# A change to a kernel

A Trainium2 kernel in raw Bass. Each change is traced through the code before it is run; then its result is given, and at the end why.

## The inputs

From the reference program:

~~~python
kernel_name = 'mk_sandwich_d1_jaxref_r4_a33b64'
~~~

The reference program's inputs, by name, type and shape:

~~~text
L0_attn_x: float32 [2, 1024, 512]
L0_attn_Wq: float32 [512, 512]
L0_attn_Wk: float32 [512, 512]
L0_attn_Wv: float32 [512, 512]
L0_attn_Wb: float32 [512, 16]
L0_attn_Wo: float32 [512, 512]
L0_attn_conv_q: float32 [4]
L0_attn_conv_k: float32 [4]
L0_attn_conv_v: float32 [4]
L0_attn_onorm_w: float32 [32]
L0_ffn_router_w: float32 [32, 512]
L0_ffn_e_bias: float32 [32]
L0_ffn_W_gate: float32 [32, 512, 256]
L0_ffn_W_up: float32 [32, 512, 256]
L0_ffn_W_down: float32 [32, 256, 512]
L0_ffn_shared_gate: float32 [512, 512]
L0_ffn_shared_up: float32 [512, 512]
L0_ffn_shared_down: float32 [512, 512]
~~~

## The kernel

This version passes the check below. Parts that the changes do not touch are left out, as marked.

~~~python
from contextlib import ExitStack
import concourse.bass as bass
from concourse import mybir
F32 = mybir.dt.float32
BF16 = mybir.dt.bfloat16
I32 = mybir.dt.int32
U32 = mybir.dt.uint32
ALU = mybir.AluOpType
ACT = mybir.ActivationFunctionType
AX_X = mybir.AxisListType.X
P = 128
B, SEQ, D = 2, 1024, 512
H, DK = 16, 32
TT = 128
STEPS = SEQ // TT
KT = D // P
CT = H * DK // P
HT = P // DK
CH = 32
HB = CH // 2
J = TT // CH
COLS = B * TT
I8 = CT * B
G = I8 * J
TAPS = 4
HALO = TAPS - 1
NE, EI = 32, 256
NG, EG = 8, 4
TOPG, TOPK = 3, 4
SCALE = 2.5
NT = B * STEPS
NTOK = B * SEQ
CAP = -(-5 * NTOK // (4 * NE))
FF = 512
FT = FF // P
LN_EPS, L2_EPS, RMS_EPS = 1e-5, 1e-6, 1e-5
SMALL = 1 + 1 + HT + 3 + 4
RING = 6
PIECES = dict(X=1, H=1, O=1, G=4, P=12, W=8, E=8, F=8, V=4, Y=4)
BANKS = dict(X=2, H=2, O=2, G=4, P=6, W=2, E=2, F=2, V=1, Y=1)
FILL = ["BXRWW", "WWW", "WWW", "PP", "GPP", "GFF", "GFF", "GFF", "FF", "HP", "P", "PP", "VVVV", "YY", "YY", "PPPPOEEEEEEEE"]
FILLS = {0: ["BGGGGXPPPPPPPPPPPP"], STEPS + 1: ["RWWWWWWWWFFFFFFFFVVVVYYYYH"], STEPS + 2: ["REEEEEEEEFFFFFFFFVVVVYYYY"]}
def step_of(body, section):
    if section in "XP":
        return body + 1
    if section in "BG":
        return body
    if section == "O":
        return body - 1
    if section in "WH" or (section == "E" and body < STEPS + 2):
        return body - 2
    return body - 3
def pieces_of(body):
    done = dict.fromkeys("BRXHOGPWEFVY", 0)
    slots = []
    for letters in FILLS.get(body, FILL):
        slot = []
        for c in letters:
            if 0 <= step_of(body, c) < STEPS and not (body == STEPS + 1 and c == "E"):
                slot.append((c, step_of(body, c), done[c]))
                done[c] += 1
        slots.append(slot)
    return slots
def all_jobs():
    order = [("X", 0, n) for n in range(BANKS["X"])] + [("P", 0, n) for n in range(BANKS["P"])]
    for body in range(STEPS + 3):
        for slot in pieces_of(body):
            for c, step, n in slot:
                if c in "BR":
                    continue
                if PIECES[c] == 1:
                    order += [(c, step, b) for b in range(BANKS[c])]
                elif n % (PIECES[c] // BANKS[c]) == 0:
                    order.append((c, step, n // (PIECES[c] // BANKS[c])))
    return {job: n for n, job in enumerate(order)}
JOBS = all_jobs()
class Ring:
    def __init__(self, banks, filled, freed):
        self.banks, self.filled, self.freed = banks, filled, freed
    def bank(self, *job):
        return self.banks[JOBS[job] % RING]
    def wait_free(self, pe, *job):
        if JOBS[job] >= RING:
            pe.wait_ge(self.freed[JOBS[job] % RING], JOBS[job] // RING)
    def wait_full(self, eng, *job):
        eng.wait_ge(self.filled[JOBS[job] % RING], JOBS[job] // RING + 1)
    def full(self, *job):
        return self.filled[JOBS[job] % RING]
    def free(self, *job):
        return self.freed[JOBS[job] % RING]
def step_part(nc, ctx, dram, shared):
    def sb(name, shape, dt=F32):
        return ctx.enter_context(nc.sbuf_tensor(name, shape, dt))
    def sem(name):
        return ctx.enter_context(nc.semaphore(name))
    (x, Wq, Wk, Wv, Wb, Wo, conv_q, conv_k, conv_v, onorm_w, router_w, e_bias,
     s_gate, s_up, s_down, x2_d, h_d, acc_d, side_d, beta_d) = dram
    wring, ident, eps_ln, iota_e = shared["wring"], shared["ident"], shared["eps_ln"], shared["iota_e"]
    before, ones, slots_i, spare, tile_1, token = (shared[n] for n in ("before", "ones", "slots_i", "spare", "tile_1", "token"))
    route_m, route_w, route_k = shared["route_m"], shared["route_w"], shared["route_k"]
    wqkv = wring[:, :].rearrange("p (s k n) -> p s k n", s=3, k=KT)
    wb = sb("wb", [P, KT, H])
    wb_h = sb("wb_h", [P, KT, H])
    wo = sb("wo", [P, CT, D])
    wr = sb("wr", [P, KT, 4 * NE])
    sg_w = sb("sg_w", [P, KT, FF])
    su_w = sb("su_w", [P, KT, FF])
    sd_w = sb("sd_w", [P, FT, D])
    taps = sb("taps", [P, 3, TAPS])
    onw = sb("onw", [P, 1])
    ebias = sb("ebias", [P, NE])
    headsm = sb("headsm", [P, P])
    upto = sb("upto", [P, CH])
    eps_l2 = sb("eps_l2", [P, 1])
    eps_rms = sb("eps_rms", [P, 1])
    iota_g = sb("iota_g", [P, NG])
    x_in = sb("x_in", [P, B, D])
    x_res = sb("x_res", [P, B, D])
    stats = sb("stats", [P, B, 6])
    mv = sb("mv", [P, 3, B, 2])
    rs = sb("rs", [P, 3, B])
    shift = sb("shift", [P, 3, B])
    xnT = sb("xnT", [P, KT, COLS])
    pre = sb("pre", [P, 3, I8, HALO + TT])
    cv = sb("cv", [P, 3, I8, TT])
    sig = sb("sig", [P, 3, I8 * TT])
    b16 = sb("b16", [H, COLS])
    beta = sb("beta", [P, CH])
    kqs = [sb(f"kq{n}", [P, G, 2, CH]) for n in range(2)]
    q_sq = sb("q_sq", [P, I8 * TT])
    k_tok = sb("k_tok", [P, G, DK])
    v_toks = [sb(f"v_tok{n}", [P, G, DK]) for n in range(2)]
    ksum = sb("ksum", [P, CH])
    weight = sb("weight", [P, CH])
    knorm = sb("knorm", [P, CH])
    knorm_tok = sb("knorm_tok", [P, G])
    prod = sig[:, 0:2, :].rearrange("p a t -> p (a t)")
    first_cols = sig[:, 2, 0:HB * HB].rearrange("p (c j) -> p c j", c=HB)
    mid_cols = sig[:, 2, HB * HB:2 * HB * HB].rearrange("p (c j) -> p c j", c=HB)
    inv_pad = sb("inv_pad", [P, 2, HB * (CH + 1)])
    inv = inv_pad[:, :, :].rearrange("p a r -> p (a r)")[:, 0:CH * CH].rearrange("p (j k) -> p j k", k=CH)
    inv_diag = inv_pad[:, :, 0:HB * CH].rearrange("p a (j k) -> p a j k", k=CH)[:, :, :, 0:HB]
    inv_ones = inv_pad[:, :, :].rearrange("p a (j r) -> p (a j) r", r=CH + 1)[:, :, 0:1]
    invT = sb("invT", [P, G, CH])
    grams = sb("grams", [P, 3, G, CH])
    resid = sb("resid", [P, I8, DK])
    unew = sb("unew", [P, I8, DK])
    state = [sb(f"state{n}", [P, I8, DK]) for n in range(2)]
    o_ch = sb("o_ch", [P, I8, TT])
    o_r = sb("o_r", [P, I8 * TT])
    x2 = sb("x2", [P, B, D])
    h = sb("h", [P, B, D])
    hT = sb("hT", [P, KT, COLS])
    sh_h = sb("sh_h", [P, FT, COLS])
    acc_sb = sb("acc_sb", [P, B, D])
    score = sb("score", [P, B, NE])
    sc = sb("sc", [P, B, NE])
    grp = sb("grp", [P, 4, B, NG, 2])
    gs = sb("gs", [P, B, NG])
    top = sb("top", [P, B, 2, 8])
    topi = sb("topi", [P, B, 2, 8], U32)
# ... lines 162 to 168 left out
    banks = [ctx.enter_context(nc.psum_tensor(f"bank{n}", [P, 512], F32)) for n in range(8)]
# ... lines 170 to 228 left out
    def quad(n):
        return slice(DK * n, DK * n + DK)
# ... lines 231 to 249 left out
        def load_x(s):
            sp.wait_ge(xnT_ready, 2 * s)
            sp.dma_start(x_in[:, :, :], x.rearrange("b (t p) d -> t p b d", p=TT)[s]).then_inc(x_loaded, 16)
        def load_residual(s):
            sp.dma_start(x_res[:, :, :], x.rearrange("b (t p) d -> t p b d", p=TT)[s]).then_inc(xres_loaded, 16)
        def rows(s):
            sp.wait_ge(h_ready, s + 1)
            sp.dma_start(x2_d.rearrange("(b t p) d -> t p b d", p=TT, b=B)[s], x2[:, :, :]).then_inc(rows_out, 16)
            sp.dma_start(h_d[0:NTOK, :].rearrange("(b t p) d -> t p b d", p=TT, b=B)[s], h[:, :, :]).then_inc(rows_out, 16)
        def shared_out(s):
            sp.wait_ge(acc_ready, s + 1)
            sp.dma_start(acc_d[0:NTOK, :].rearrange("(b t p) d -> t p b d", p=TT, b=B)[s], acc_sb[:, :, :]).then_inc(acc_out, 16)
# ... lines 262 to 264 left out
        def move_beta(s):
            sp.wait_ge(beta_ready, s + 1)
            if s > 0:
                sp.wait_ge(beta_in, 16 * s)
            sp.dma_start(beta_d[:, :], b16[:, :]).then_inc(beta_out, 16)
            sp.wait_ge(beta_out, 16 * (s + 1))
            if s > 0:
                sp.wait_ge(weight_done, s)
            sp.dma_start(beta[:, :], beta_d.rearrange("h (g c) -> (h g) c", c=CH)).then_inc(beta_in, 16)
# ... lines 274 to 319 left out
        def alone(ins):
            made[0] += 1
            ins.then_inc(consts_go, 1)
            pool.wait_ge(consts_go, made[0])
# ... lines 324 to 334 left out
    def _(pe):
# ... lines 336 to 346 left out
        def betas(s):
            pe.wait_ge(small_in, 16 * SMALL)
            pe.wait_ge(heads_ready, 1)
            pe.wait_ge(xnT_ready, 2 * (s + 1))
            if s > 1:
                pe.wait_ge(o_out, J * (s - 1))
            for kt in range(KT):
                m = te.matmul(ps_c[1][0:H, COLS:2 * COLS], wb_h[:, kt, :], xnT[:, kt, :], start=(kt == 0), stop=(kt == KT - 1))
            m.then_inc(beta_done, 1)
# ... lines 356 to 368 left out
        def gram(s, j):
# ... lines 370 to 377 left out
            m.then_inc(ring.full("G", s, j), 1)
        def core(s, fill):
            kq, gram_q = kqs[s % 2], 1 + s % 2
            for j in range(J):
# ... lines 382 to 417 left out
        def output_squares(s):
            pe.wait_ge(sums_ready, s + 1)
            for half in range(2):
                ring.wait_free(pe, "O", s, half)
                bank = ring.bank("O", s, half)
                for c in range(2):
                    cols = slice((2 * half + c) * COLS, (2 * half + c + 1) * COLS)
                    m = te.matmul(bank[:, c * COLS:(c + 1) * COLS], headsm[:, :], o_r[:, cols], start=True, stop=True)
                m.then_inc(ring.full("O", s, half), 1)
        def out_proj(s, b, ct):
            if ct == 0:
                pe.wait_ge(on_ready, s + 1)
                pe.wait_ge(wo_scaled, 1)
                ring.wait_free(pe, "W", s, b)
            bank = ring.bank("W", s, b)
            m = te.matmul(bank[:, :], o_ch[:, ct * B + b, :], wo[:, ct, :], start=(ct == 0), stop=(ct == CT - 1))
            if ct == CT - 1:
                m.then_inc(ring.full("W", s, b), 1)
# ... lines 436 to 445 left out
        def router(s):
            pe.wait_ge(hT_ready, 2 * (s + 1))
            pe.wait_ge(beta_ready, min(s + 4, STEPS))
            pe.wait_ge(o_out, J * min(s + 2, STEPS))
            for b in range(B):
                for kt in range(KT):
                    m = te.matmul(ps_c[1][:, b * P:(b + 1) * P], hT[:, kt, b * TT:(b + 1) * TT], wr[:, kt, :], start=(kt == 0), stop=(kt == KT - 1))
            m.then_inc(score_done, 1)
# ... lines 454 to 466 left out
        def shared_down(s, section, ft):
            b = "VY".index(section)
            if ft == 0:
                pe.wait_ge(hid_ready, s + 1)
                ring.wait_free(pe, section, s, 0)
            bank = ring.bank(section, s, 0)
            m = te.matmul(bank[:, :], sh_h[:, ft, b * TT:(b + 1) * TT], sd_w[:, ft, :], start=(ft == 0), stop=(ft == FT - 1))
            if ft == FT - 1:
                m.then_inc(ring.full(section, s, 0), 1)
# ... lines 476 to 506 left out
        for body in range(STEPS + 3):
            if 0 <= body - 1 < STEPS:
                core(body - 1, fill_for(body))
            else:
                fill_for(body)(0)
    @block.scalar
    def _(act):
# ... lines 514 to 516 left out
        def link(ins):
            Steps.count += 1
            ins.then_inc(act_step, 1)
            act.wait_ge(act_step, Steps.count)
        def end_steps():
            act.sem_clear(act_step)
            Steps.count = 0
        def rstd(n, s):
            act.wait_ge(stats_ready[n], s + 1)
            link(sc_e.activation(rs[:, n, :], mv[:, n, :, 1], ACT.Ln, bias=eps_ln[:, 0:1]))
            sc_e.activation(rs[:, n, :], rs[:, n, :], ACT.Exp, scale=-0.5).then_inc(rs_ready[n], 1)
        def sigmoid(dst, src, done=None):
            link(sc_e.activation(dst, src, ACT.Exp, scale=-1.0))
            link(sc_e.activation(dst, dst, ACT.Ln, bias=1.0))
            return sc_e.activation(dst, dst, ACT.Exp, scale=-1.0)
        def release(*job):
            act.sem_inc(ring.free(*job), 1)
        def take_x(s):
            for n in range(2):
                ring.wait_full(act, "X", s, n)
                link(sc_e.activation(xnT[:, 2 * n:2 * n + 2, :], ring.bank("X", s, n)[:, :].rearrange("p (k c) -> p k c", k=2), ACT.Copy))
                release("X", s, n)
                act.sem_inc(xnT_ready, 1)
        def take_beta(s):
            act.wait_ge(beta_done, s + 1)
            if s > 0:
                act.wait_ge(beta_out, 16 * s)
            link(sc_e.activation(b16[:, :], ps_c[1][0:H, COLS:2 * COLS], ACT.Exp, scale=-1.0))
            link(sc_e.activation(b16[:, :], b16[:, :], ACT.Ln, bias=1.0))
            sc_e.activation(b16[:, :], b16[:, :], ACT.Exp, scale=-1.0).then_inc(beta_ready, 1)
        def take_projection(s, n):
            a, half = n // 2, n % 2
            w = (1, 0, 2)[a]
            if s > 0 and half == 0:
                act.wait_ge(halo_done, 3 * (s - 1) + a + 1)
                if w == 2:
                    act.wait_ge(v_turned, s)
                else:
                    act.wait_ge(kq_ready, 2 * s)
            ring.wait_full(act, "P", s, n)
            bank = ring.bank("P", s, n)[:, :].rearrange("p (i t) -> p i t", t=TT)
            sc_e.activation(pre[:, w, 4 * half:4 * half + 4, HALO:], bank, ACT.Copy)
            link(sc_e.activation(cv[:, w, 4 * half:4 * half + 4, :], bank, ACT.Copy, scale=taps[:, w, TAPS - 1:TAPS]))
            release("P", s, n)
            if half == 1:
                act.sem_inc(pre_ready[w], 1)
        def silu_factor(s, w):
            act.wait_ge(conv_done[w], s + 1)
            slot = (1, 0, 2)[w]
            sigmoid(sig[:, slot, :], cv[:, w, :, :].rearrange("p i t -> p (i t)")).then_inc(sig_ready[w], 1)
        def square_q(s):
            act.wait_ge(kq_ready, 2 * (s + 1))
            sc_e.activation(q_sq[:, :].rearrange("p (g c) -> p g c", c=CH), kqs[s % 2][:, :, 1, :], ACT.Square).then_inc(qsq_ready, 1)
        def key_norms(s):
            act.wait_ge(ksum_ready, s + 1)
            link(sc_e.activation(knorm[:, :], ksum[:, :], ACT.Ln))
            sc_e.activation(knorm[:, :], knorm[:, :], ACT.Exp, scale=0.5).then_inc(knorm_ready, 1)
        def take_new(s, j):
            act.wait_ge(solved, J * s + j + 1)
            sc_e.activation(unew[:, :, :], ps_c[(j + 1) % 2][:, 0:256].rearrange("p (i d) -> p i d", d=DK), ACT.Copy).then_inc(unew_ready, 1)
        def take_output(s, j):
            act.wait_ge(o_done, J * s + j + 1)
            link(sc_e.activation(o_ch[:, :, j * CH:(j + 1) * CH], ps_c[j % 2][:, :].rearrange("p (i a c) -> p i a c", a=2, c=CH)[:, :, 1, :], ACT.Copy))
            act.sem_inc(o_out, 1)
        def square_output():
            sc_e.activation(o_r[:, :], o_ch[:, :, :].rearrange("p i t -> p (i t)"), ACT.Square).then_inc(osq_ready, 1)
        def output_norm(s):
            ring.wait_full(act, "O", s, 1)
            for half in range(2):
                part = o_r[:, half * 512:(half + 1) * 512]
                ring.wait_full(act, "O", s, half)
                link(sc_e.activation(part, ring.bank("O", s, half)[:, :], ACT.Ln, bias=eps_rms[:, 0:1]))
                release("O", s, half)
                link(sc_e.activation(part, part, ACT.Exp, scale=-0.5))
            act.sem_inc(onorm_ready, 1)
        def take_h(s):
            for n in range(2):
                ring.wait_full(act, "H", s, n)
                link(sc_e.activation(hT[:, 2 * n:2 * n + 2, :], ring.bank("H", s, n)[:, :].rearrange("p (k c) -> p k c", k=2), ACT.Copy))
                release("H", s, n)
                act.sem_inc(hT_ready, 1)
        def take_scores(s):
            act.wait_ge(score_done, s + 1)
            if s > 0:
                act.wait_ge(score_used, s)
            link(sc_e.activation(score[:, :, :], ps_c[1][:, 0:256].rearrange("p (b e) -> p b e", b=B)[:, :, 0:NE], ACT.Exp, scale=-1.0))
            link(sc_e.activation(score[:, :, :], score[:, :, :], ACT.Ln, bias=1.0))
            sc_e.activation(score[:, :, :], score[:, :, :], ACT.Exp, scale=-1.0).then_inc(score_ready, 1)
        def scale_y(s):
            act.wait_ge(shift_ready[1], s + 1)
            if s > 0:
                act.wait_ge(rows_out, 32 * s)
            for b in range(B):
                link(sc_e.activation(x2[:, b, :], ring.bank("W", s, b)[:, :], ACT.Identity, bias=shift[:, 1, b:b + 1], scale=rs[:, 1, b:b + 1]))
                release("W", s, b)
            act.sem_inc(y_scaled, 1)
        def scale_h(s):
            act.wait_ge(shift_ready[2], s + 1)
            for b in range(B):
                last = sc_e.activation(h[:, b, :], x2[:, b, :], ACT.Identity, bias=shift[:, 2, b:b + 1], scale=rs[:, 2, b:b + 1])
            last.then_inc(h_ready, 1)
        def gate_factor(s, half):
            section = "EF"[half]
            ring.wait_full(act, section, s, 0)
            sigmoid(sh_h[:, 2 * half:2 * half + 2, :], ring.bank(section, s, 0)[:, :].rearrange("p (f c) -> p f c", f=2)).then_inc(gate_sig, 1)
        def take_shared(s, b):
            if b == 0:
                act.wait_ge(acc_out, 32 + 16 * s)
                act.wait_ge(side_zero, 16 * (STEPS + 1))
            ring.wait_full(act, "VY"[b], s, 0)
            link(sc_e.activation(acc_sb[:, b, :], ring.bank("VY"[b], s, 0)[:, :], ACT.Copy))
            release("VY"[b], s, 0)
            if b == B - 1:
                act.sem_inc(acc_ready, 1)
        sc_e.preload_act_table_set("natural_log_exp_and_others")
        act.wait_ge(first_consts, 1)
        rstd(0, 0)
        take_x(0)
        act.wait_ge(consts, 1)
        act.wait_ge(small_in, 16 * SMALL)
        for n in range(BANKS["P"]):
            take_projection(0, n)
        take_beta(0)
        for w in (1, 0, 2):
            silu_factor(0, w)
        rstd(0, 1)
        take_x(1)
        key_norms(0)
        rstd(0, 2)
        for n in range(BANKS["P"]):
            take_projection(1, n)
        end_steps()
        def body(s):
            core, last, old = s - 1, s - 2, s - 3
            new = s < STEPS
            nxt = s + 1 < STEPS
            if new:
                take_beta(s)
            if nxt:
                take_x(s + 1)
            if old >= 0:
                take_scores(old)
            take_new(core, 0)
            if new:
                silu_factor(s, 1)
                silu_factor(s, 0)
            take_output(core, 0)
            if last >= 0:
                rstd(1, last)
                scale_y(last)
            if nxt:
                take_projection(s + 1, 0)
            take_new(core, 1)
            if nxt:
                take_projection(s + 1, 1)
            if new:
                silu_factor(s, 2)
            if last >= 0:
                rstd(2, last)
            take_output(core, 1)
            if last >= 0:
                scale_h(last)
            if old >= 0:
                gate_factor(old, 1)
            if new:
                key_norms(s)
            take_new(core, 2)
            if last >= 0:
                take_h(last)
            if nxt:
                take_projection(s + 1, 2)
            take_output(core, 2)
            if nxt:
                take_projection(s + 1, 3)
            square_q(core)
            if old >= 0:
                take_shared(old, 0)
            take_new(core, 3)
            take_output(core, 3)
            square_output()
            if s + 2 < STEPS:
                rstd(0, s + 2)
            if old >= 0:
                take_shared(old, 1)
            if nxt:
                take_projection(s + 1, 4)
                take_projection(s + 1, 5)
            output_norm(core)
            if last >= 0:
                gate_factor(last, 0)
            end_steps()
        for s in range(1, STEPS + 1):
            body(s)
        take_scores(STEPS - 2)
        rstd(1, STEPS - 1)
        scale_y(STEPS - 1)
        gate_factor(STEPS - 2, 1)
        rstd(2, STEPS - 1)
        scale_h(STEPS - 1)
        for b in range(B):
            take_shared(STEPS - 2, b)
        take_h(STEPS - 1)
        take_scores(STEPS - 1)
        for half in range(2):
            gate_factor(STEPS - 1, half)
        for b in range(B):
            take_shared(STEPS - 1, b)
    @block.vector
    def _(dve):
        v = nc.vector
        class Steps:
            count = 0
        def link(ins):
            Steps.count += 1
            ins.then_inc(dve_step, 1)
            dve.wait_ge(dve_step, Steps.count)
        def end_steps():
            dve.sem_clear(dve_step)
            Steps.count = 0
        def flat(ap):
            return ap.rearrange("p i t -> p (i t)")
        def moments(n, s, srcs):
            for b in range(B):
                last = v.bn_stats(stats[:, b, :], srcs[b])
            link(last)
            for b in range(B):
                last = v.bn_aggr(mv[:, n, b, :], stats[:, b, :])
            last.then_inc(stats_ready[n], 1)
        def first_moments(s):
            dve.wait_ge(x_loaded, 16 * (s + 1))
            moments(0, s, [x_in[:, b, :] for b in range(B)])
        def first_scale(s):
            dve.wait_ge(rs_ready[0], s + 1)
            for b in range(B):
                last = v.tensor_scalar(x_in[:, b, :], x_in[:, b, :], mv[:, 0, b, 0:1], rs[:, 0, b:b + 1], ALU.subtract, ALU.mult)
            last.then_inc(xn_ready, 1)
        def first_norm(s):
            first_moments(s)
            first_scale(s)
        def conv(a, w, s):
            conv_begin(w, s)
            conv_end(w, s)
        def tap(w, n):
            out = cv[:, w, :, :]
            link(v.scalar_tensor_tensor(out=out, in0=pre[:, w, :, n:n + TT], scalar=taps[:, w, n:n + 1], in1=out, op0=ALU.mult, op1=ALU.add))
        def conv_begin(w, s):
            dve.wait_ge(pre_ready[w], s + 1)
            tap(w, 0)
        def conv_end(w, s):
            tap(w, 1)
            tap(w, 2)
            dve.sem_inc(conv_done[w], 1)
            link(v.tensor_copy(pre[:, w, :, 0:HALO], pre[:, w, :, TT:TT + HALO]))
            dve.sem_inc(halo_done, 1)
        def silu_kq(a, w, s):
            slot = (1, 0, 2)[w]
            dve.wait_ge(sig_ready[w], s + 1)
            link(v.tensor_tensor(kqs[s % 2][:, :, a, :], flat(cv[:, w, :, :]).rearrange("p (g c) -> p g c", c=CH), sig[:, slot, :].rearrange("p (g c) -> p g c", c=CH), ALU.mult))
            dve.sem_inc(kq_ready, 1)
        def silu_v(s):
            dve.wait_ge(sig_ready[2], s + 1)
            link(v.tensor_tensor(flat(cv[:, 2, :, :]), flat(cv[:, 2, :, :]), sig[:, 2, :], ALU.mult))
        def turn_v(s):
            link(v.transpose(v_toks[s % 2][:, :, :], flat(cv[:, 2, :, :]).rearrange("p (g c) -> p g c", c=CH)))
            dve.sem_inc(v_turned, 1)
        def turn_k(s):
            link(v.transpose(k_tok[:, :, :], kqs[s % 2][:, :, 0, :]))
        def masks(s, j):
            ring.wait_full(dve, "G", s, j)
            bank = ring.bank("G", s, j)[:, :].rearrange("p (i a c) -> p a i c", i=I8, a=2)
            both = grams[:, 0:2 + s % 2:1 + s % 2, :, :].rearrange("p a (i j) c -> p j a i c", j=J)[:, j]
            link(v.tensor_tensor(both, bank, upto[:, :].rearrange("p (a i c) -> p a i c", i=1, a=1).to_broadcast([P, 2, I8, CH]), ALU.mult))
            dve.sem_inc(ring.free("G", s, j), 1)
        def problems():
            link(v.transpose(inv, grams[:, 0, :, :].rearrange("p g c -> p c g")))
        def row_weights(s):
            link(v.tensor_scalar(ksum[:, :].rearrange("p (c o) -> p c o", o=1), inv_ones, L2_EPS, None, ALU.add))
            dve.sem_inc(ksum_ready, 1)
            link(v.reciprocal(weight[:, :], ksum[:, :]))
            dve.wait_ge(beta_in, 16 * (s + 1))
            link(v.scalar_tensor_tensor(out=weight[:, :], in0=weight[:, :], scalar=-1.0, in1=beta[:, :], op0=ALU.mult, op1=ALU.mult))
            dve.sem_inc(weight_done, 1)
            halves = weight[:, :].rearrange("p (a j o) -> p a j o", a=2, o=1)
            link(v.tensor_tensor(inv_diag, inv_diag, halves.to_broadcast([P, 2, HB, HB]), ALU.mult))
            link(v.memset(inv_ones, 1.0))
        def column_weights():
            halves = weight[:, :].rearrange("p (a o k) -> p a o k", a=2, o=1)
            link(v.tensor_tensor(inv_diag, inv_diag, halves.to_broadcast([P, 2, HB, HB]), ALU.mult))
        def scale_v(s):
            dve.wait_ge(knorm_ready, s + 1)
            link(v.transpose(knorm_tok[:, :], knorm[:, :]))
            v_tok = v_toks[s % 2]
            link(v.tensor_tensor(v_tok[:, :, :], v_tok[:, :, :], knorm_tok[:, :].rearrange("p (g o) -> p g o", o=1).to_broadcast([P, G, DK]), ALU.mult))
        def inverse_diagonal(columns):
            for j in columns:
                n = HB - 1 - j
                t = prod[:, 0:2 * n * j].rearrange("p (a i k) -> p a i k", a=2, k=j)
                link(v.tensor_tensor(t, inv_diag[:, :, j + 1:HB, j:j + 1].to_broadcast([P, 2, n, j]),
                                     inv_diag[:, :, j:j + 1, 0:j].to_broadcast([P, 2, n, j]), ALU.mult))
                link(v.tensor_tensor(inv_diag[:, :, j + 1:HB, 0:j], inv_diag[:, :, j + 1:HB, 0:j], t, ALU.add))
        def turn_first():
            link(v.tensor_copy(first_cols, inv[:, 0:HB, 0:HB].rearrange("p j c -> p c j")))
        def product(out, left, right, rows, cols, inner):
            t = prod[:, 0:rows * cols * inner].rearrange("p (i k j) -> p i k j", i=rows, k=cols)
            link(v.tensor_tensor(t, left.rearrange("p i (o j) -> p i o j", o=1).to_broadcast([P, rows, cols, inner]),
                                 right.rearrange("p (o k) j -> p o k j", o=1).to_broadcast([P, rows, cols, inner]), ALU.mult))
            link(v.tensor_reduce(out, t, AX_X, ALU.add))
        def below_times_first(n):
            c0, nc_, j0 = ((0, 8, 0), (8, 8, 8))[n]
            product(mid_cols[:, c0:c0 + nc_, :], first_cols[:, c0:c0 + nc_, j0:HB], inv[:, HB:CH, j0:HB], nc_, HB, HB - j0)
        def second_times(n):
            r0, nr, nj = ((0, 8, 8), (8, 8, 16))[n]
            product(inv[:, HB + r0:HB + r0 + nr, 0:HB], inv[:, HB + r0:HB + r0 + nr, HB:HB + nj], mid_cols[:, :, 0:nj], nr, HB, nj)
        def inverse_by_token():
            link(v.transpose(invT[:, :, :].rearrange("p g c -> p c g"), inv))
            dve.sem_inc(inv_ready, 1)
        def hidden_gate(s, half):
            gate = "EF"[half], s, 0
            out = sh_h[:, 2 * half:2 * half + 2, :].rearrange("p f c -> p (f c)")
            dve.wait_ge(gate_sig, 2 * s + half + 1)
            link(v.tensor_tensor(out, ring.bank(*gate)[:, :], out, ALU.mult))
            dve.sem_inc(ring.free(*gate), 1)
        def hidden_up(s, half):
            up = "EF"[half], s, 1
            out = sh_h[:, 2 * half:2 * half + 2, :].rearrange("p f c -> p (f c)")
            ring.wait_full(dve, *up)
            link(v.tensor_tensor(out, ring.bank(*up)[:, :], out, ALU.mult))
            dve.sem_inc(ring.free(*up), 1)
            if half == 1:
                dve.sem_inc(hid_ready, 1)
        def residual(s, j):
            dve.wait_ge(ks_done, J * s + j + 1)
            link(v.transpose(resid[:, :, :], ps_c[j % 2][:, :].rearrange("p (i a c) -> p i a c", a=2, c=CH)[:, :, 0, :]))
            v.tensor_tensor(resid[:, :, :], resid[:, :, :], v_toks[s % 2][:, :, :].rearrange("p (i j) d -> p j i d", j=J)[:, j], ALU.subtract).then_inc(resid_ready, 1)
        def next_state(s, j):
            now, new = state[j % 2], state[(j + 1) % 2]
            dve.wait_ge(ds_done, J * s + j + 1)
            v.tensor_tensor(new[:, :, :], now[:, :, :], ps_c[(j + 1) % 2][:, 0:256].rearrange("p (i d) -> p i d", d=DK), ALU.add).then_inc(state_ready, 1)
        def output_sums(s):
            dve.wait_ge(qsq_ready, s + 1)
            dve.wait_ge(osq_ready, s + 1)
            v.scalar_tensor_tensor(out=o_r[:, :], in0=q_sq[:, :], scalar=RMS_EPS * DK * DK, in1=o_r[:, :], op0=ALU.mult, op1=ALU.add).then_inc(sums_ready, 1)
        def scale_output(s):
            dve.wait_ge(onorm_ready, s + 1)
            v.tensor_tensor(flat(o_ch[:, :, :]), flat(o_ch[:, :, :]), o_r[:, :], ALU.mult).then_inc(on_ready, 1)
        def rows_moments(s):
            for b in range(B):
                ring.wait_full(dve, "W", s, b)
            moments(1, s, [ring.bank("W", s, b)[:, :] for b in range(B)])
        def mean_shift(n, s):
            dve.wait_ge(rs_ready[n], s + 1)
            v.scalar_tensor_tensor(out=shift[:, n, :], in0=mv[:, n, :, 0], scalar=-1.0, in1=rs[:, n, :], op0=ALU.mult, op1=ALU.mult).then_inc(shift_ready[n], 1)
        def rows_residual(s):
            dve.wait_ge(y_scaled, s + 1)
            dve.wait_ge(xres_loaded, 16 * (s + 1))
            link(v.tensor_tensor(x2[:, :, :], x2[:, :, :], x_res[:, :, :], ALU.add))
            moments(2, s, [x2[:, b, :] for b in range(B)])
        def one_hot(dst, index, iota, n, count, width):
            t = hot[:, 0:B * count * width].rearrange("p (b k e) -> p b k e", b=B, k=count)
            link(v.tensor_tensor(t, iota[:, :].rearrange("p (a b e) -> p a b e", a=1, b=1).to_broadcast([P, B, count, width]),
                                 index[:, :, n, 0:count].rearrange("p b (k o) -> p b k o", o=1).to_broadcast([P, B, count, width]), ALU.is_equal))
            link(v.tensor_reduce(dst[:, :, :], t.rearrange("p b k e -> p b e k"), AX_X, ALU.add))
        def route_scores(s):
            dve.wait_ge(score_ready, s + 1)
            link(v.tensor_tensor(sc[:, :, :], score[:, :, :], ebias[:, :].rearrange("p (o e) -> p o e", o=1).to_broadcast([P, B, NE]), ALU.add))
            four = sc[:, :, :].rearrange("p b (g e) -> p b g e", e=EG)
            v.tensor_tensor(grp[:, 0, :, :, :], four[:, :, :, 0:2], four[:, :, :, 2:4], ALU.max)
            link(v.tensor_tensor(grp[:, 1, :, :, :], four[:, :, :, 0:2], four[:, :, :, 2:4], ALU.min))
            hi, lo = grp[:, 0], grp[:, 1]
            v.tensor_tensor(grp[:, 2, :, :, 0], hi[:, :, :, 0], hi[:, :, :, 1], ALU.max)
            v.tensor_tensor(grp[:, 2, :, :, 1], hi[:, :, :, 0], hi[:, :, :, 1], ALU.min)
            link(v.tensor_tensor(grp[:, 3, :, :, 0], lo[:, :, :, 0], lo[:, :, :, 1], ALU.max))
            link(v.tensor_tensor(grp[:, 3, :, :, 1], grp[:, 2, :, :, 1], grp[:, 3, :, :, 0], ALU.max))
            link(v.tensor_tensor(gs[:, :, :], grp[:, 2, :, :, 0], grp[:, 3, :, :, 1], ALU.add))
        def route_groups(s):
            four = sc[:, :, :].rearrange("p b (g e) -> p b g e", e=EG)
            for b in range(B):
                link(v.max(top[:, b, 0, :], gs[:, b, :]))
                last = v.max_index(topi[:, b, 0, :], top[:, b, 0, :], gs[:, b, :])
            link(last)
            link(v.tensor_copy(topf[:, :, 0, :], topi[:, :, 0, :]))
            one_hot(gmask, topf, iota_g, 0, TOPG, NG)
            link(v.tensor_tensor(masked[:, :, :].rearrange("p b (g e) -> p b g e", e=EG), four,
                                 gmask[:, :, :].rearrange("p b (g o) -> p b g o", o=1).to_broadcast([P, B, NG, EG]), ALU.mult))
        def route_experts(s):
            for b in range(B):
                link(v.max(top[:, b, 1, :], masked[:, b, :]))
                last = v.max_index(topi[:, b, 1, :], top[:, b, 1, :], masked[:, b, :])
            link(last)
            link(v.tensor_copy(topf[:, :, 1, :], topi[:, :, 1, :]))
            one_hot(picked, topf, iota_e, 1, TOPK, NE)
            link(v.tensor_tensor(weigh[:, :, :], picked[:, :, :], score[:, :, :], ALU.mult))
            dve.sem_inc(score_used, 1)
            link(v.tensor_reduce(wsum[:, :], weigh[:, :, :], AX_X, ALU.add))
            link(v.tensor_scalar(wsum[:, :], wsum[:, :], 1e-20, None, ALU.add))
            link(v.reciprocal(wsum[:, :], wsum[:, :]))
            v.scalar_tensor_tensor(out=route_w[:, :, s, :], in0=weigh[:, :, :], scalar=SCALE,
                                   in1=wsum[:, :].rearrange("p (b o) -> p b o", o=1).to_broadcast([P, B, NE]), op0=ALU.mult, op1=ALU.mult)
            v.tensor_copy(route_m[:, :, s, :], picked[:, :, :])
            link(v.tensor_copy(route_k[:, :, s, :], topf[:, :, 1, 0:TOPK]))
        first_norm(0)
        dve.wait_ge(consts, 1)
        dve.wait_ge(small_in, 16 * SMALL)
        for a, w in enumerate((1, 0, 2)):
            conv(a, w, 0)
        for a, w in enumerate((1, 0)):
            silu_kq(a, w, 0)
        silu_v(0)
        turn_v(0)
        turn_k(0)
        for j in range(J):
            masks(0, j)
        first_norm(1)
        dve.wait_ge(weights_in, 16 * 4)
        for ct in range(CT):
            last = v.tensor_scalar(wo[:, ct, :], wo[:, ct, :], onw[:, 0:1], None, ALU.mult)
        last.then_inc(wo_scaled, 1)
        problems()
        row_weights(0)
        inverse_diagonal(range(1, HB - 1))
        column_weights()
        turn_first()
        for n in range(2):
            below_times_first(n)
        first_norm(2)
        scale_v(0)
        for n in range(2):
            second_times(n)
        inverse_by_token()
        end_steps()
        def body(s):
            core, last, old = s - 1, s - 2, s - 3
            new = s < STEPS
            residual(core, 0)
            if new:
                conv(0, 1, s)
                conv(1, 0, s)
            next_state(core, 0)
            if new:
                silu_kq(0, 1, s)
            if old >= 0:
                hidden_gate(old, 0)
                hidden_up(old, 0)
            if new:
                silu_kq(1, 0, s)
            if last >= 0:
                rows_moments(last)
            if new:
                conv_begin(2, s)
            if last >= 0:
                mean_shift(1, last)
            residual(core, 1)
            if new:
                conv_end(2, s)
            if last >= 0:
                rows_residual(last)
            if new:
                masks(s, 0)
            if last >= 0:
                mean_shift(2, last)
            next_state(core, 1)
            if new:
                masks(s, 1)
            if old >= 0:
                route_scores(old)
            if new:
                masks(s, 2)
                silu_v(s)
                turn_v(s)
                masks(s, 3)
                problems()
            residual(core, 2)
            if old >= 0:
                hidden_gate(old, 1)
            if new:
                row_weights(s)
            next_state(core, 2)
            if old >= 0:
                hidden_up(old, 1)
                route_groups(old)
            if new:
                inverse_diagonal(range(1, 8))
                scale_v(s)
            residual(core, 3)
            if new:
                inverse_diagonal(range(8, HB - 1))
                column_weights()
                turn_first()
            next_state(core, 3)
            if new:
                turn_k(s)
            if s + 2 < STEPS:
                first_moments(s + 2)
            if new:
                below_times_first(0)
            output_sums(core)
            if s + 2 < STEPS:
                first_scale(s + 2)
            if new:
                below_times_first(1)
            if old >= 0:
                route_experts(old)
            if new:
                second_times(0)
            scale_output(core)
            if new:
                second_times(1)
                inverse_by_token()
            end_steps()
        for s in range(1, STEPS + 1):
            body(s)
        hidden_gate(STEPS - 2, 0)
        hidden_up(STEPS - 2, 0)
        rows_moments(STEPS - 1)
        mean_shift(1, STEPS - 1)
        hidden_gate(STEPS - 2, 1)
        rows_residual(STEPS - 1)
        hidden_up(STEPS - 2, 1)
        mean_shift(2, STEPS - 1)
        for s in (STEPS - 2, STEPS - 1):
            route_scores(s)
            route_groups(s)
            route_experts(s)
        for half in range(2):
            hidden_gate(STEPS - 1, half)
            hidden_up(STEPS - 1, half)
def expert_part(nc, ctx, dram, shared):
    def sb(name, shape, dt=F32):
        return ctx.enter_context(nc.sbuf_tensor(name, shape, dt))
    def sem(name):
        return ctx.enter_context(nc.semaphore(name))
    W_gate, W_up, W_down, x2_d, h_d, acc_d, side_d, out = dram
    wring, ident, eps, iota_e = shared["wring"], shared["ident"], shared["eps_ln"], shared["iota_e"]
    before, ones, slots_i, spare, tile_1, token = (shared[n] for n in ("before", "ones", "slots_i", "spare", "tile_1", "token"))
    route_m, route_w, route_k = shared["route_m"], shared["route_w"], shared["route_k"]
    FACTS = 5
    QT = NT // 4
    SLOTS = 8
    TURNS_E = NE // SLOTS
    LAST = NE - 4
    XG = 8
    FIRST = 4
    ZQ = 4
    ZR = STEPS // ZQ
    per_expert = 3 * EI * KT
    more = [sb(f"wring{q}", [P, per_expert]) for q in range(2, SLOTS)]
    slots = [wring[:, q * per_expert:(q + 1) * per_expert] for q in range(2)] + [m[:, :] for m in more]
    w_gate = [w[:, 0:1024].rearrange("p (k i) -> p k i", k=KT) for w in slots]
    w_up = [w[:, 1024:2048].rearrange("p (k i) -> p k i", k=KT) for w in slots]
    w_down = [w[:, 2048:3072].rearrange("p (k d) -> p k d", k=2) for w in slots]
    pick_of = sb("pick_of", [P, NT, TOPK, NE], BF16)
    w_part = sb("w_part", [P, 3, NT, NE], BF16)
    rest = sb("rest", [P, NT, NE])
    fact = sb("fact", [P, NT, TOPK, FACTS, NE], BF16)
    place = sb("place", [P, NT, NE])
    chosen = sb("chosen", [P, NT, TOPK, NE])
    slot = sb("slot", [P, NT, TOPK])
    at_slot = sb("at_slot", [P, NT, TOPK, CAP], BF16)
    table = sb("table", [P, FACTS, NE])
    row_f = sb("row_f", [P, NE])
    tmp_f = sb("tmp_f", [P, NE])
    row_i = sb("row_i", [P, NE], I32)
    slot_w = sb("slot_w", [P, NE])
    gidx = [sb(f"gidx{q}", [P, 1], I32) for q in range(XG)]
    sidx = [sb(f"sidx{q}", [P, 1], I32) for q in range(4)]
    xg = [sb(f"xg{q}", [P, D]) for q in range(4)]
    xg += [chosen[:, 4 * q:4 * q + 4, :, :].rearrange("p t k e -> p (t k e)") for q in range(4)]
    xgT = [sb(f"xgT{q}", [P, KT, P]) for q in range(2)]
    sg = [sb(f"sg{q}", [P, 2, CAP]) for q in range(2)]
    hid = [sb(f"hid{q}", [P, 2, CAP]) for q in range(2)]
    ys = [sb(f"ys{q}", [P, D]) for q in range(4)]
    r_all = sb("r_all", [P, NT, D])
    a_in = [slots[q][:, 0:ZR * B * D].rearrange("p (r b d) -> p r b d", r=ZR, b=B) for q in range(ZQ)]
    z_st = [sb(f"z_st{q}", [P, B, 6]) for q in range(ZQ)]
    z_mv = [sb(f"z_mv{q}", [P, B, 2]) for q in range(ZQ)]
    z_rs = [sb(f"z_rs{q}", [P, B]) for q in range(ZQ)]
    z_shift = [sb(f"z_shift{q}", [P, B]) for q in range(ZQ)]
    ps_x = [ctx.enter_context(nc.psum_tensor(f"ps_x{q}", [P, 512], F32)) for q in range(2)]
    ps_g = [ctx.enter_context(nc.psum_tensor(f"ps_g{q}", [P, 512], F32)) for q in range(2)]
    ps_y = [ctx.enter_context(nc.psum_tensor(f"ps_y{q}", [P, 512], F32)) for q in range(2)]
    ps_p = ctx.enter_context(nc.psum_tensor("ps_p", [P, 512], F32))
    ps_t = ctx.enter_context(nc.psum_tensor("ps_t", [P, 512], F32))
    padded = sem("padded")
    counted = sem("counted")
    picks_ready = sem("picks_ready")
    tile_facts = sem("tile_facts")
    token_facts = sem("token_facts")
    facts_ready = sem("facts_ready")
    slots_ready = sem("slots_ready")
    table_done = sem("table_done")
    rows_ready = sem("rows_ready")
    w_in = [sem(f"w_in{q}") for q in range(SLOTS)]
    gidx_ready = sem("gidx_ready")
    gathered = [sem(f"gathered{q}") for q in range(XG)]
    turned = sem("turned")
    xgT_ready = sem("xgT_ready")
    gu_done = sem("gu_done")
    sg_ready = sem("sg_ready")
    gated = sem("gated")
    hid_ready = sem("hid_ready")
    y_done = sem("y_done")
    ys_ready = sem("ys_ready")
    sidx_ready = sem("sidx_ready")
    added = sem("added")
    added_side = sem("added_side")
    side_in = [sem(f"side_in{n}") for n in range(STEPS)]
    r_in = sem("r_in")
    z_in = [sem(f"z_in{n}") for n in range(STEPS)]
    z_stats = sem("z_stats")
    z_rstd = sem("z_rstd")
    z_shifts = sem("z_shifts")
    z_norm = sem("z_norm")
    z_first = sem("z_first")
    z_second = sem("z_second")
    z_out = sem("z_out")
    dve_chain = sem("dve_chain")
    act_chain = sem("act_chain")
    pool_passed = sem("pool_passed")
    block = ctx.enter_context(nc.Block())
    acc_t = acc_d[0:NTOK, :].rearrange("(p t b) d -> t p b d", p=P, b=B)
    side_t = side_d[0:NTOK, :].rearrange("(p t b) d -> t p b d", p=P, b=B)
    out_t = out.rearrange("b s d -> (b s) d").rearrange("(p t b) d -> t p b d", p=P, b=B)
    tile_in = [a_in[n // ZR][:, n % ZR, :, :] for n in range(STEPS)]
    def over_experts(eng, step):
        for q in range(SLOTS):
            step(q, q)
        with eng.Fori(1, TURNS_E - 1) as r:
            for q in range(SLOTS):
                step(SLOTS * r + q, q)
        for q in range(SLOTS):
            step(NE - SLOTS + q, q)
    def since(eng, semaphore, e, count, each=1):
        if not (isinstance(e, int) and count <= 0):
            eng.wait_ge(semaphore, each * count)
    def to_side(e, q):
        return q % 2 == 1 and not (isinstance(e, int) and e >= LAST)
    def wait_added(eng, e, q):
        if to_side(e, q):
            eng.wait_ge(added_side, 16 * (e // 2 + 1) if isinstance(e, int) else 8 * (e - q) + 16 * (q // 2 + 1))
        elif isinstance(e, int) and e >= LAST:
            eng.wait_ge(added, 16 * (LAST // 2 + e - LAST + 1))
        else:
            eng.wait_ge(added, 16 * (e // 2 + 1) if isinstance(e, int) else 8 * (e - q) + 16 * (q // 2 + 1))
    @block.sync
    def _(sp):
        def load(e, q):
            since(sp, y_done, e, e - SLOTS + 1)
            if isinstance(e, int) and e == FIRST:
                for n in range(FIRST):
                    sp.wait_ge(gathered[n], 16)
            sp.dma_start(w_gate[q], W_gate.rearrange("e (p k) i -> e p k i", k=KT)[e]).then_inc(w_in[q], 16)
            sp.dma_start(w_up[q], W_up.rearrange("e (p k) i -> e p k i", k=KT)[e]).then_inc(w_in[q], 16)
            sp.dma_start(w_down[q], W_down.rearrange("e (k p) d -> e p k d", p=P)[e]).then_inc(w_in[q], 16)
# ... lines 1170 to 1183 left out
    def _(pool):
# ... lines 1185 to 1191 left out
        def gather(e, q):
            since(pool, turned, e, e - XG + 1)
            g.tensor_copy(gidx[q % XG][0:CAP, :], row_i[0:CAP, bass.ds(e, 1)]).then_inc(gidx_ready, 1)
            pool.wait_ge(gidx_ready, e + 1)
            pool.sem_inc(pool_passed, 1)
            g.indirect_dma_start(out=xg[q % XG][0:CAP, :], out_offset=None, in_=h_d[:, :],
                                 in_offset=bass.IndirectOffsetOnAxis(ap=gidx[q % XG][0:CAP, 0:1], axis=0)).then_inc(gathered[q % XG], 16)
# ... lines 1199 to 1211 left out
        AHEAD = 5
        def step(e, q):
            gather(e, q)
            if not (isinstance(e, int) and e < AHEAD):
                scatter(e - AHEAD, (q - AHEAD) % SLOTS)
# ... lines 1217 to 1246 left out
        def turn(e, q):
            x = xg[q % XG][0:CAP, :].rearrange("c (p k) -> c k p", k=KT)
            pe.wait_ge(gathered[q % XG], 16 * (e // XG + 1) if isinstance(e, int) else 2 * (e - q) + 16)
            since(pe, xgT_ready, e, e - 1)
            for k in range(KT):
                m = te.transpose(ps_x[q % 2][:, k * P:k * P + CAP], x[:, k, :], ident[0:CAP, 0:CAP])
            m.then_inc(turned, 1)
# ... lines 1254 to 1263 left out
        def down(e, q):
            pe.wait_ge(hid_ready, e + 1)
            since(pe, ys_ready, e, e - 1)
            for i in range(2):
                m = te.matmul(ps_y[q % 2][0:CAP, :], hid[q % 2][:, i, :], w_down[q][:, i, :], start=(i == 0), stop=(i == 1))
            m.then_inc(y_done, 1)
        def step(e, q):
            turn(e, q)
            if not (isinstance(e, int) and e < 2):
                down(e - 2, (q - 2) % SLOTS)
            gate_up(e, q)
# ... lines 1275 to 1280 left out
        def rows(e, q):
            act.wait_ge(turned, e + 1)
            since(act, gu_done, e, e - 1)
            sc_e.activation(xgT[q % 2][:, :, 0:CAP], ps_x[q % 2][:, :].rearrange("p (k c) -> p k c", k=KT)[:, :, 0:CAP], ACT.Copy).then_inc(xgT_ready, 1)
# ... lines 1285 to 1293 left out
        def step(e, q):
            rows(e, q)
            if not (isinstance(e, int) and e < 1):
                gate(e - 1, (q - 1) % SLOTS)
# ... lines 1298 to 1303 left out
        def z_inverse(r, q):
            act.wait_ge(z_stats, ZQ * r + q + 1)
            sc_e.activation(z_rs[q][:, :], z_mv[q][:, :, 1], ACT.Ln, bias=eps[:, 0:1]).then_inc(act_chain, 1)
            act.wait_ge(act_chain, 1)
            act.sem_clear(act_chain)
            sc_e.activation(z_rs[q][:, :], z_rs[q][:, :], ACT.Exp, scale=-0.5).then_inc(z_rstd, 1)
        def z_scale(r, q):
            act.wait_ge(z_shifts, ZQ * r + q + 1)
            for b in range(B):
                last = sc_e.activation(tile_in[ZQ * r + q][:, b, :], tile_in[ZQ * r + q][:, b, :], ACT.Identity, bias=z_shift[q][:, b:b + 1], scale=z_rs[q][:, b:b + 1])
            last.then_inc(z_norm, 1)
# ... lines 1315 to 1324 left out
        def link(ins):
            Steps.count += 1
            ins.then_inc(dve_chain, 1)
            dve.wait_ge(dve_chain, Steps.count)
        def end_steps():
            dve.sem_clear(dve_chain)
            Steps.count = 0
        w32 = route_w[:, :, :, :].rearrange("p b t e -> p (b t) e")
        picks = route_k[:, :, :, :].rearrange("p b t k -> p (b t) k")
        def over_picks(ap):
            return ap.rearrange("p t (o e) -> p t o e", o=1).to_broadcast([P, NT, TOPK, NE])
# ... lines 1336 to 1363 left out
        def gate(e, q):
            dve.wait_ge(sg_ready, e + 1)
            since(dve, y_done, e, e - 1)
            gates = ps_g[q % 2][:, :].rearrange("p (a i c) -> p a i c", a=2, i=2)[:, :, :, 0:CAP]
            v.tensor_tensor(hid[q % 2][:, :, :], gates[:, 0], sg[q % 2][:, :, :], ALU.mult).then_inc(gated, 1)
            dve.wait_ge(gated, e + 1)
            v.tensor_tensor(hid[q % 2][:, :, :], gates[:, 1], hid[q % 2][:, :, :], ALU.mult).then_inc(hid_ready, 1)
        def weigh(e, q):
            dve.wait_ge(y_done, e + 1)
            if not (isinstance(e, int) and e < 4):
                wait_added(dve, e - 4, (q - 4) % SLOTS)
            v.tensor_scalar(ys[q % 4][0:CAP, :], ps_y[q % 2][0:CAP, :], slot_w[0:CAP, bass.ds(e, 1)], None, ALU.mult).then_inc(ys_ready, 1)
        def step(e, q):
            if not (isinstance(e, int) and e < 1):
                gate(e - 1, (q - 1) % SLOTS)
            if not (isinstance(e, int) and e < 2):
                weigh(e - 2, (q - 2) % SLOTS)
# ... lines 1381 to 1393 left out
        def z_bias(r, q):
            dve.wait_ge(z_rstd, ZQ * r + q + 1)
            v.scalar_tensor_tensor(out=z_shift[q][:, :], in0=z_mv[q][:, :, 0], scalar=-1.0, in1=z_rs[q][:, :], op0=ALU.mult, op1=ALU.mult).then_inc(z_shifts, 1)
        def z_add(r, q):
            n = ZQ * r + q
            dve.wait_ge(z_norm, n + 1)
            dve.wait_ge(r_in, 16)
            v.tensor_tensor(tile_in[n][:, 0, :], tile_in[n][:, 0, :], r_all[:, 2 * n, :], ALU.add).then_inc(z_first, 1)
# ... lines 1402 to 1408 left out
def delta_moe_layer(nc, x, Wq, Wk, Wv, Wb, Wo, conv_q, conv_k, conv_v, onorm_w, router_w, e_bias,
                    W_gate, W_up, W_down, s_gate, s_up, s_down, out):
    x2_d = nc.dram_tensor("x2_rows", [NTOK, D], F32, kind="Internal").ap()
    h_d = nc.dram_tensor("h_rows", [NTOK + CAP, D], F32, kind="Internal").ap()
    beta_d = nc.dram_tensor("beta_rows", [H, COLS], F32, kind="Internal").ap()
    acc_d = nc.dram_tensor("moe_rows", [NTOK + CAP, D], F32, kind="Internal").ap()
    side_d = nc.dram_tensor("side_rows", [NTOK + CAP, D], F32, kind="Internal").ap()
    with ExitStack() as both:
        def sb(name, shape, dt=F32):
            return both.enter_context(nc.sbuf_tensor(name, shape, dt))
# ... lines 1419 to 1426 left out
            before=sb("before", [P, P], BF16),
# ... lines 1428 to 1437 left out
_INS = ["attn_x", "attn_Wq", "attn_Wk", "attn_Wv", "attn_Wb", "attn_Wo", "attn_conv_q", "attn_conv_k", "attn_conv_v",
        "attn_onorm_w", "ffn_router_w", "ffn_e_bias", "ffn_W_gate", "ffn_W_up", "ffn_W_down",
        "ffn_shared_gate", "ffn_shared_up", "ffn_shared_down"]
_TURNED = {"ffn_router_w", "ffn_shared_gate", "ffn_shared_up", "ffn_shared_down"}
def kernel(**inputs):
# ... lines 1443 to 1448 left out
    for name in _INS:
# ... lines 1450 to 1452 left out
        args.append(nc.dram_tensor(f"in_{name}", a.shape, _mybir.dt.from_np(a.dtype), kind="ExternalInput").ap())
    out = nc.dram_tensor("out_0", (B, SEQ, D), _mybir.dt.from_np(_np.dtype("float32")), kind="ExternalOutput").ap()
# ... lines 1455 to 1458 left out
~~~

## The check

Each version is built for the chip and then run in the instruction-level simulator with its race detector on. The run must end, and the outputs must be finite and agree with the reference within bounds. A version can fail by a data race, a semaphore race, a deadlock, NaN or inf, wrong values, a read of memory that it has not written, or a refusal by the build. The simulator fills memory that was never written with NaN and refuses most reads of bytes that still belong to an earlier tile.

## Change 1, to the kernel above

~~~diff
--- before.py
+++ after.py
@@ -38,7 +38,7 @@
 RING = 6
 PIECES = dict(X=1, H=1, O=1, G=4, P=12, W=8, E=8, F=8, V=4, Y=4)
 BANKS = dict(X=2, H=2, O=2, G=4, P=6, W=2, E=2, F=2, V=1, Y=1)
-FILL = ["BXRWW", "WWW", "WWW", "PP", "GPP", "GFF", "GFF", "GFF", "FF", "HP", "P", "PP", "VVVV", "YY", "YY", "PPPPOEEEEEEEE"]
+FILL = ["BXRWW", "WWW", "WWW", "PP", "GPP", "GFF", "GFF", "GFF", "FFPP", "HPP", "PP", "VVVV", "YYYY", "PP", "", "EEEEOEEEE"]
 FILLS = {0: ["BGGGGXPPPPPPPPPPPP"], STEPS + 1: ["RWWWWWWWWFFFFFFFFVVVVYYYYH"], STEPS + 2: ["REEEEEEEEFFFFFFFFVVVVYYYY"]}
 def step_of(body, section):
     if section in "XP":
@@ -681,29 +681,29 @@
             if new:
                 key_norms(s)
             take_new(core, 2)
+            if nxt:
+                take_projection(s + 1, 2)
             if last >= 0:
                 take_h(last)
             if nxt:
-                take_projection(s + 1, 2)
+                take_projection(s + 1, 3)
+                take_projection(s + 1, 4)
             take_output(core, 2)
-            if nxt:
-                take_projection(s + 1, 3)
             square_q(core)
+            if s + 2 < STEPS:
+                rstd(0, s + 2)
             if old >= 0:
                 take_shared(old, 0)
             take_new(core, 3)
-            take_output(core, 3)
-            square_output()
-            if s + 2 < STEPS:
-                rstd(0, s + 2)
             if old >= 0:
                 take_shared(old, 1)
             if nxt:
-                take_projection(s + 1, 4)
                 take_projection(s + 1, 5)
-            output_norm(core)
+            take_output(core, 3)
+            square_output()
             if last >= 0:
                 gate_factor(last, 0)
+            output_norm(core)
             end_steps()
         for s in range(1, STEPS + 1):
             body(s)
@@ -990,32 +990,32 @@
                 hidden_gate(old, 1)
             if new:
                 row_weights(s)
-            next_state(core, 2)
             if old >= 0:
                 hidden_up(old, 1)
                 route_groups(old)
             if new:
                 inverse_diagonal(range(1, 8))
+            next_state(core, 2)
+            if new:
                 scale_v(s)
-            residual(core, 3)
-            if new:
                 inverse_diagonal(range(8, HB - 1))
                 column_weights()
                 turn_first()
-            next_state(core, 3)
-            if new:
-                turn_k(s)
             if s + 2 < STEPS:
                 first_moments(s + 2)
+            residual(core, 3)
             if new:
                 below_times_first(0)
+            if old >= 0:
+                route_experts(old)
+            next_state(core, 3)
+            if new:
+                turn_k(s)
             output_sums(core)
+            if new:
+                below_times_first(1)
             if s + 2 < STEPS:
                 first_scale(s + 2)
-            if new:
-                below_times_first(1)
-            if old >= 0:
-                route_experts(old)
             if new:
                 second_times(0)
             scale_output(core)
~~~

### Trace

1. Hunks in order.
- `FILL`: PE slots 8 to 15 change. P pieces move to slots 8, 9, 10 and 13, Y collapses into slot 12, slot 14 is empty, and slot 15 becomes `EEEEOEEEE`. `JOBS` is rebuilt, so ring banks and `filled`/`freed` counts change.
- ACT body: `take_projection` 2 to 5, `take_h`, `rstd(0, s + 2)`, `take_shared(old, 1)` and `take_output(core, 3)` move; `gate_factor(last, 0)` now precedes `output_norm(core)`.
- DVE body: `next_state(core, 2)`, `residual(core, 3)`, `next_state(core, 3)`, `turn_k`, `first_moments`, `route_experts` and `below_times_first` move.

2. Piece counts. New P: 2 (slot 3) + 2 (slot 4) + 2 + 2 + 2 + 2 = 12. F is 8, W 8, E 8, V 4, Y 4, H 1, O 1, G 4. The list still has 16 entries, so no section is lost.

3. New job order of a full body, from `all_jobs` (a bank opens every `PIECES // BANKS` pieces):
0 X0, 1 X1, 2 W0, 3 W1, 4 P0, 5 G0, 6 P1, 7 G1, 8 F0, 9 G2, 10 G3, 11 F1, 12 P2, 13 H0, 14 H1, 15 P3, 16 P4, 17 V, 18 Y, 19 P5, 20 E0, 21 O0, 22 O1, 23 E1.
The old tail was 18 P4, 19 P5, 20 O0, 21 O1, 22 E0, 23 E1. The change therefore moves E0 from two places before the next body's X0 to four places before it.

4. Who must free what? `wait_free` asks for the job six back in the same bank. Before the change the next body's W0 needed O0 and W1 needed O1, both released by ACT in `output_norm` of the earlier body; P0, in slot 3, needed E0. After it, W0 needs E0, W1 needs O0, P0 needs O1 and G0 needs E1.

5. Do the first bodies reach this? Body 1 has no E (step -1) and ends P4, P5, O0, O1. In body 2, W0 comes after X0 and X1, so six back is P4, which ACT releases in body 1. Body 2 has E for step 0 and ends P5, E0, O0, O1, E1. In body 3 the sequence E0, O0, O1, E1, X0, X1, W0 puts E0 of step 0 exactly six before W0 of step 1.

6. When is E0 of step 0 freed? Only `hidden_gate(s, 0)` has `dve.sem_inc(ring.free(*gate), 1)` for `("E", 0, 0)`. DVE calls it as `hidden_gate(old, 0)` with old = 0, in `body(3)`. ACT's `gate_factor` reads that bank but releases nothing. In `body(3)` the call stands after `next_state(core, 0)`, whose wait is `dve.wait_ge(ds_done, J * s + j + 1)` with core = 2, that is 9. The DVE hunk does not move this call.

7. Can PE post `ds_done` 9 before it issues W0? The body of `core` is partly left out, so its placement has to come from the consumers. ACT `body(3)` begins with `take_beta(3)` (wait on `beta_done` 4), `take_x(4)` and `take_scores(0)` (wait on `score_done` 1), and only then `take_new(2, 0)`. Those three waits are met by B, X and R, all in slot 0, `BXRWW`. The state update of chunk 0 consumes `unew`, and `next_state` reads it from the same `ps_c[(j + 1) % 2][:, 0:256]` that `take_new` must first empty. So slot 0 has to precede the update that posts `ds_done` 9. The two W pieces end that slot, and the first one has ct = 0 and calls `ring.wait_free(pe, "W", s, b)`.

8. Cycle in body 3: PE stands at W0 for the release of E0. DVE would give that release after `next_state(2, 0)`, which waits for `ds_done` 9. PE posts that only after W0. PE's matmuls issue in program order and a wait on its queue holds what follows. Nothing else increments that `freed` semaphore for the missing turn. The old order escaped because E0 was wanted only by P0 in slot 3, matching ACT's `take_projection(s + 1, 0)` after `take_output(core, 0)`.

9. ACT's new tail: `gate_factor(last, 0)` before `output_norm(core)` needs E0 full. PE fills E0 before O, so that order agrees. `take_h` after `take_projection(s + 1, 2)` agrees with P2 before H0. Neither helps W0.

10. DVE moves: `residual(core, 3)` still precedes `next_state(core, 3)`, and `turn_k(s)` still follows it. `route_experts(old)` stays after `route_groups(old)`. `prod` and `mid_cols` are still used in sequence through `link`. No earlier fault appears here, before body 3.

11. Weighing: the ring cycle follows from program order and counts on any schedule, first met in body 3. The one inference is that the chunk-0 state update follows slot 0, which ACT's order forces. The forecast is that the run stops with PE, DVE and ACT waiting on each other.

Verdict before the run: it deadlocks (chance of passing: 4 in 100).

### Result

The version deadlocked.

~~~text
DeadlockException: Deadlock detected!
simulate(): machine quiescent with 23 timeline(s) still parked — deadlock:
  core 0 I-10904: parked on SemWait { wait: SyncWait { sync_type: semaphore, id: 96, ant_name: Some("barrier_Pool_Activation_PE_DVE_SP_gather"), wait_mode: sem_ge_imm, wait_value: Some(4), wait_reg: None }, receive_overhead_ns: 8 }
  core 0 I-123: parked on SemWait { wait: SyncWait { sync_type: semaphore, id: 170, ant_name: Some("h_ready"), wait_mode: sem_ge_imm, wait_value: Some(2), wait_reg: None }, receive_overhead_ns: 0 }
  core 0 I-2166: parked on SemWait { wait: SyncWait { sync_type: semaphore, id: 108, ant_name: Some("freed2"), wait_mode: sem_ge_imm, wait_value: Some(9), wait_reg: None }, receive_overhead_ns: 29 }
  core 0 I-7496: parked on SemWait { wait: SyncWait { sync_type: semaphore, id: 159, ant_name: Some("solved"), wait_mode: sem_ge_imm, wait_value: Some(9), wait_reg: None }, receive_overhead_ns: 8 }
[cut]
~~~

## Trying a fix

Step 8 found this fault. The message's `freed2` count 9 is job 56, W0 of step 1, six after job 50, E0 of step 0; `solved` 9 is ACT's `take_new(2, 0)`. Restoring O before E moves E0's release back to P0 in slot 3.

~~~diff
--- before.py
+++ after.py
@@ -39,5 +39,5 @@
 PIECES = dict(X=1, H=1, O=1, G=4, P=12, W=8, E=8, F=8, V=4, Y=4)
 BANKS = dict(X=2, H=2, O=2, G=4, P=6, W=2, E=2, F=2, V=1, Y=1)
-FILL = ["BXRWW", "WWW", "WWW", "PP", "GPP", "GFF", "GFF", "GFF", "FFPP", "HPP", "PP", "VVVV", "YYYY", "PP", "", "EEEEOEEEE"]
+FILL = ["BXRWW", "WWW", "WWW", "PP", "GPP", "GFF", "GFF", "GFF", "FFPP", "HPP", "PP", "VVVV", "YYYY", "PP", "", "OEEEEEEEE"]
 FILLS = {0: ["BGGGGXPPPPPPPPPPPP"], STEPS + 1: ["RWWWWWWWWFFFFFFFFVVVVYYYYH"], STEPS + 2: ["REEEEEEEEFFFFFFFFVVVVYYYY"]}
 def step_of(body, section):
~~~

The full-body tail becomes P5, O0, O1, E0, E1. The next X0 needs Y, X1 needs P5, W0 and W1 need O0 and O1, and only P0 and G0 need E0 and E1, as in the passing kernel. ACT's `gate_factor(last, 0)` now waits for E behind O, but PE needs nothing from `output_norm` to fill E. The risk left is V in slot 11 or the moved ACT waits against left-out lines of `core`; their printed releases come earlier, so passing is likely. Chance of passing: 87 in 100.

The patched version passed the check.

The pass confirms that O before E cures the cycle without an added wait; the version was not run on a chip. It gives up E's first bank ahead of O, and keeps the other moves, none of which was tested alone. The forecast's "as in the passing kernel" is false for "The next X0 needs Y": there X0 needed P4. The forecast's risk in `core` concerned left-out lines.

## Why change 1 failed

A bank's release must not stand, on the engine that gives it, behind a wait that the blocked engine has still to satisfy. The rule comes from the code's waits: `wait_free` on PE, and DVE's program order in `body`.

Before the change `hidden_gate(old, 0)` stood after `next_state(core, 0)` too, and the job order alone kept that safe: six before W0 stood O0, which ACT freed in the earlier body.

The Trainium skill's page on debugging hangs lists unsatisfiable semaphore waits as a cause of hangs, so a chip would hang too (not run).

The trace in hindsight. The forecast of a deadlock was right. Steps 3 to 6 decided it, and they hold: E0 sits six jobs before the next body's W0, and only `hidden_gate` frees it. Steps 7 and 8 rested on left-out lines of `core` for "PE posts that only after W0". The wait on `solved` shows that the chunk-0 solve was not reached. The pass of the patched version, which changes only the order of the last slot and leaves every DVE call where it was, supports the rest.

To carry over. When a fill order that numbers jobs in a shared bank ring is changed, recompute for each job the one that held its bank before, and check that its release does not stand, on the releasing engine, behind a wait that the blocked engine must still satisfy.
